# A change to a kernel

A Trainium2 kernel in raw Bass. Each change is traced through the code before it is run; then its result is given, and at the end why.

## The inputs

The reference program's inputs, by name, type and shape:

~~~text
L0_attn_x: float32 [16, 256, 128]
L0_attn_W_attn: float32 [128, 384]
L0_attn_b_attn: float32 [384]
L0_attn_W_proj: float32 [128, 128]
L0_attn_b_proj: float32 [128]
L0_attn_bias_table: float32 [32, 16]
L0_ffn_base_w: float32 [128, 128]
L0_ffn_base_b: float32 [128]
L0_ffn_lora_A: float32 [128, 8]
L0_ffn_lora_B: float32 [8, 8, 128]
L0_ffn_router_w: float32 [8, 128]
L0_ffn_router_b: float32 [8]
L1_attn_Wq: float32 [512, 128]
L1_attn_Wk: float32 [512, 128]
L1_attn_Wv: float32 [1024, 128]
L1_attn_Wg: float32 [1024, 128]
L1_attn_Wo: float32 [128, 1024]
L1_attn_gn_weight: float32 [1024]
L1_attn_gn_bias: float32 [1024]
L1_ffn_router_w: float32 [16, 128]
L1_ffn_bias: float32 [16]
L1_ffn_gate_w: float32 [16, 128, 128]
L1_ffn_up_w: float32 [16, 128, 128]
L1_ffn_down_w: float32 [16, 128, 128]
L1_ffn_sh_gate_w: float32 [128, 256]
L1_ffn_sh_up_w: float32 [128, 256]
L1_ffn_sh_down_w: float32 [256, 128]
~~~

## The kernel

This version passes the check below. Parts that the changes do not touch are left out, as marked.

~~~python
from contextlib import ExitStack
import concourse.bass as bass
from concourse import mybir
P = 128
F32 = mybir.dt.float32
F32R = mybir.dt.float32r
BF16 = mybir.dt.bfloat16
ALU = mybir.AluOpType
ACT = mybir.ActivationFunctionType
AX = mybir.AxisListType
BATCHES, T, C = 16, 256, 128
TILES = BATCHES * T // P
# ... lines 13 to 21 left out
    most = max(lead for lead, _ in stages)
    assert most <= units
    for step in range(-most, 0):
        for lead, emit in stages:
# ... lines 26 to 33 left out
        for lead, emit in stages:
# ... lines 35 to 49 left out
        first = taken[0]
# ... lines 51 to 59 left out
def ffn_lora_phase(nc, tag, banks, used, x_res, ident, neg_half, w, background, x_first=None, x_rest=None, split=None):
    U = 4
    with ExitStack() as ctx:
        def sb(name, shape, dt=F32):
            return ctx.enter_context(nc.sbuf_tensor(f"{tag}_{name}", shape, dt))
        bank = bank_taker(banks)
        def sem(name):
            return new_sem(nc, used, f"{tag}_{name}")
# ... lines 68 to 79 left out
        gate = sb("gate", [P, 2, GROUP, LORA_E], BF16)
# ... lines 81 to 85 left out
        ps_o = bank([LORA_ROWS + 1, 2, GT])
# ... lines 87 to 92 left out
        om_transposed, omT_ready, y_ready, x_updated = sem("om_transposed"), sem("omT_ready"), sem("y_ready"), sem("x_updated")
        block = ctx.enter_context(nc.Block())
        def count(it, u, back=0):
            return it * U + (u + 1 - back)
        def wait_free(engine, semaphore, value):
            if not isinstance(value, int) or value > 0:
                engine.wait_ge(semaphore, value)
# ... lines 100 to 123 left out
            def normalise(it, u):
                p = u % 2
                xg = x_group(it, u)
                dve.wait_ge(rstd_done, count(it, u))
                wait_free(dve, xn_transposed, count(it, u, 2))
                for j in range(GROUP):
                    last = dve.tensor_scalar(xn[:, p, j, :], xg[:, j, :], mv[:, p, j, 0:1], rstd[:, p, j:j + 1],
                                             ALU.subtract, ALU.mult)
                last.then_inc(xn_ready, 1)
# ... lines 133 to 255 left out
def moe_phase(nc, tag, banks, used, x_res, ident, neg_half, w, slots, y_rows, background, split=None, finish=None):
    with ExitStack() as ctx:
        def sb(name, shape, dt=F32):
            return ctx.enter_context(nc.sbuf_tensor(f"{tag}_{name}", shape, dt))
# ... lines 260 to 265 left out
        def sb(name, shape, dt=F32):
            return ctx.enter_context(nc.sbuf_tensor(f"{tag}_{name}", shape, dt))
        bank = bank_taker(banks)
        def sem(name):
            return new_sem(nc, used, f"{tag}_{name}")
# ... lines 271 to 276 left out
        rows = sb("rows", [P, TILES, ROW])
        x_hi = sb("x_hi", [P, GROUPS, GT], F32R)
        x_lo = sb("x_lo", [P, GROUPS, GT], F32R)
# ... lines 280 to 287 left out
        first = sb("first", [P, SG])
# ... lines 289 to 327 left out
        ps_a, ps_y = bank([P, 512]), bank([P, GT])
# ... lines 329 to 337 left out
        x_hi_ready, x_split, logits_ready, score_ready = sem("x_hi_ready"), sem("x_split"), sem("logits_ready"), sem("score_ready")
# ... lines 339 to 341 left out
        hu_ready, gated_ready, act_ready, act_transposed = sem("hu_ready"), sem("gated_ready"), sem("act_ready"), sem("act_transposed")
        actT_ready, down_done, shared_added = sem("actT_ready"), sem("down_done"), sem("shared_added")
        block = ctx.enter_context(nc.Block())
        def wait_free(engine, semaphore, value):
            if value > 0:
                engine.wait_ge(semaphore, value)
# ... lines 348 to 394 left out
                    lambda: dve.tensor_tensor(biased[:, :, :], score[:, :, :], w["bias"][:, :].unsqueeze(1).to_broadcast([P, SEG, MOE_E]), ALU.add),
# ... lines 396 to 569 left out
            def normalise(g):
                act.wait_ge(shift_done, g + 1)
                for j in range(g * GROUP, (g + 1) * GROUP):
                    last = act.activation(rows[:, j, 0:C], x_res[:, j, :], ACT.Identity, bias=shift[:, j:j + 1], scale=rstd[:, j:j + 1])
                last.then_inc(xn_ready, 1)
# ... lines 575 to 687 left out
        def sb(name, shape, dt=F32):
            return ctx.enter_context(nc.sbuf_tensor(f"{tag}_{name}", shape, dt))
        bank = bank_taker(banks)
        def sem(name):
            return new_sem(nc, used, f"{tag}_{name}")
        taken = sb("taken", [P, RB, ROW])
        x_hi = sb("block_x_hi", [P, 2, P], F32R)
        x_lo = sb("block_x_lo", [P, 2, P], F32R)
# ... lines 696 to 699 left out
        back = sb("back", [P, TILES, C])
        ps_h, ps_u, ps_a = bank([P, 2, 512]), bank([P, 2, 512]), bank([P, 2, 512])
        ps_x, ps_y = bank([P, 512])[:, 0:P], bank([P, 512])[:, 0:C]
# ... lines 703 to 705 left out
        x_transposed, x_hi_ready, x_split = sem("block_transposed"), sem("block_hi_ready"), sem("block_split")
        h_ready, u_ready, gated_ready, act_ready = sem("block_h_ready"), sem("block_u_ready"), sem("block_gated_ready"), sem("block_act_ready")
        act_transposed, actT_by_act, actT_by_dve = sem("block_act_transposed"), sem("actT_by_act"), sem("actT_by_dve")
        down_done, y_copied, x_updated = sem("block_down_done"), sem("y_copied"), sem("x_updated")
        block = ctx.enter_context(nc.Block())
        def wait_free(engine, semaphore, value):
            if value > 0:
                engine.wait_ge(semaphore, value)
# ... lines 714 to 850 left out
BATCH_TILES = T // P
HEAD_GROUPS = HEADS // 4
SLOTS = 4
WIDTH = 3 * P
NUM_BUCKETS, MAX_DISTANCE = 32, 128
MASKED = -1.0e30
def attention_phase(nc, tag, banks, used, x_res, ident, neg_half, w, background):
    GU = 2
    U = GU * HEADS
    Z, PR = 4, 8
    SCALE = HEAD_D ** -0.5
    with ExitStack() as ctx:
        def sb(name, shape, dt=F32):
            return ctx.enter_context(nc.sbuf_tensor(f"{tag}_{name}", shape, dt))
        bank = bank_taker(banks)
        def sem(name):
            return new_sem(nc, used, f"{tag}_{name}")
# ... lines 868 to 873 left out
        x_hi, x_lo = sb("x_hi", [P, GU, T], F32R), sb("x_lo", [P, GU, T], F32R)
# ... lines 875 to 885 left out
        ps_s, ps_p = bank([P, 2, 512]), bank([P, 2, 512])
        ps_qk, ps_av, ps_heads = bank([P, 2, T]), bank([P, 512])[:, 0:T], bank([P, 512])
        ps_heads = ps_heads[:, 0:T].rearrange("p (j i d) -> p j i d", j=BATCH_TILES, d=32)
        ps_f = bank([P, 512])
        ps_x = ps_v = ps_yT = ps_out = ps_f[:, 0:T]
        ones_set = sem("ones_set")
        stats_done, aggr_done, eps_added, rstd_done, xn_ready = (sem(n) for n in ("stats_done", "aggr_done", "eps_added", "rstd_done", "xn_ready"))
        xn_transposed, xnT_ready, v_projected, v_ready = (sem(n) for n in ("xn_transposed", "xnT_ready", "v_projected", "v_ready"))
        qk_projected, qk_copied, qk_hi_done, stack_ready = (sem(n) for n in ("qk_projected", "qk_copied", "qk_hi_done", "stack_ready"))
        scores_ready, biased_done, shifted0, shifted1 = (sem(n) for n in ("scores_ready", "biased_done", "shifted0", "shifted1"))
        z_transposed, prob_ready, av_done, avT_ready, inv_done, y_ready = (sem(n) for n in ("z_transposed", "prob_ready", "av_done", "avT_ready", "inv_done", "y_ready"))
        heads_transposed = sem("heads_transposed")
        x_hi_ready, x_split, x_biased = sem("x_hi_ready"), sem("x_split"), sem("x_biased")
        y_transposed, yT_ready, out_ready, x_updated = (sem(n) for n in ("y_transposed", "yT_ready", "out_ready", "x_updated"))
        block = ctx.enter_context(nc.Block())
        def unit(it, k, back=0):
            return it * U + (k + 1 - back)
        def seq(it, k, back=0):
            return it * GU + (k // HEADS + 1 - back)
        def wait_free(engine, semaphore, value):
            if not isinstance(value, int) or value > 0:
                engine.wait_ge(semaphore, value)
        def per_seq(at, emit):
            def stage(it, k):
                if k % HEADS == at:
                    emit(it, k)
            return stage
# ... lines 913 to 917 left out
            def stage(it, k):
                if k % 4 == 3:
                    emit(it, k)
            return stage
        def fours(it, k, back=0):
            return it * (U // 4) + (k // 4 + 1 - back)
        def hg_count(it, k, hg, back=0):
# ... lines 925 to 943 left out
            def normalise(it, k):
                p = k // HEADS % GU
                xs = x_seq(it, k)
                dve.wait_ge(rstd_done, seq(it, k))
                wait_free(dve, xn_transposed, seq(it, k, 1))
                for j in range(BATCH_TILES):
                    last = dve.tensor_scalar(xn[:, j, :], xs[:, j, :], mv[:, p, j, 0:1], rstd[:, p, j:j + 1],
                                             ALU.subtract, ALU.mult)
                last.then_inc(xn_ready, 1)
# ... lines 953 to 1061 left out
        def _(pe):
# ... lines 1063 to 1068 left out
            def project_v(it, k):
                p = k // HEADS % GU
                pe.wait_ge(xnT_ready, seq(it, k))
                for j in range(BATCH_TILES):
                    last = pe.matmul(ps_v[:, j * C:(j + 1) * C], xnT[:, p, j * P:(j + 1) * P], w["v_w"][:, :], start=True, stop=True)
                last.then_inc(v_projected, 1)
            def project_qk(it, k, hg):
                p = k // HEADS % GU
                if hg == 0:
                    pe.wait_ge(x_split, seq(it, k))
                wait_free(pe, qk_copied, hg_count(it, k, hg, 1))
                for i in range(2):
                    w_hi, w_lo = w["qk_hi"][:, i, hg, :], w["qk_lo"][:, i, hg, :]
                    pe.matmul(ps_qk[:, i, :], w_hi, x_hi[:, p, :], start=True, stop=False)
                    pe.matmul(ps_qk[:, i, :], w_hi, x_lo[:, p, :], start=False, stop=False)
                    last = pe.matmul(ps_qk[:, i, :], w_lo, x_hi[:, p, :], start=False, stop=True)
                last.then_inc(qk_projected, 1)
# ... lines 1086 to 1094 left out
            def transpose_z(it, k):
                pe.wait_ge(shifted0, unit(it, k))
                pe.wait_ge(shifted1, unit(it, k))
                wait_free(pe, prob_ready, unit(it, k, 2))
                for j in range(3):
                    last = pe.transpose(ps_p[:, k % 2, j * P:(j + 1) * P], z[:, k % Z, j * P:(j + 1) * P], ident[:, :])
                last.then_inc(z_transposed, 1)
            def attend(it, k):
# ... lines 1103 to 1110 left out
                for i in range(4):
                    pr, rows = prob[:, (k - 3 + i) % PR, :], slice(32 * i, 32 * i + 32)
                    last = pe.matmul(ps_av[rows, P:T], v_aug[:, p, 1, 4 * hg + i, :], pr[:, T:], start=False, stop=True, skip_group_check=True)
                last.then_inc(av_done, 1)
            def transpose_heads(it, k):
                pe.wait_ge(avT_ready, fours(it, k))
                wait_free(pe, y_ready, fours(it, k, 1))
                for j in range(BATCH_TILES):
                    last = pe.transpose(ps_heads[:, j].rearrange("p i d -> p (i d)"), avT[:, k // 4 % 2, j * P:(j + 1) * P], ident[:, :])
                last.then_inc(heads_transposed, 1)
            def transpose_y(it, k):
                pe.wait_ge(y_ready, fours(it, k))
                ahead = seq(it, k, -2)
                pe.wait_ge(v_ready, min(ahead, BATCHES) if isinstance(ahead, int) else ahead)
# ... lines 1125 to 1127 left out
            def project_out(it, k):
                pe.wait_ge(yT_ready, seq(it, k))
                for j in range(BATCH_TILES):
                    last = pe.matmul(ps_out[:, j * C:(j + 1) * C], yT[:, j * P:(j + 1) * P], w["proj_w"][:, :], start=True, stop=True)
                last.then_inc(out_ready, 1)
# ... lines 1133 to 1148 left out
def attention_weights(nc, ctx):
    def sb(name, shape, dt=F32):
        return ctx.enter_context(nc.sbuf_tensor(name, shape, dt))
# ... lines 1152 to 1166 left out
def flip_bias(nc, banks, used, w, weights_loaded, spread):
# ... lines 1168 to 1171 left out
    rows, out = flat(w["reversed_rows"]), flat(w["rel_bias"])
    with nc.Block() as block:
        @block.scalar
        def _(act):
            act.wait_ge(weights_loaded, len(ATTENTION_LOADS) * 16)
            act.mul(w["q_bias"], w["q_bias"], HEAD_D ** -0.5)
            act.copy(flat(w["qk_hi"]), flat(w["qk_w"])).then_inc(hi_done, 1)
            for n in range(0, chunks, 2):
                act.wait_ge(flipped, n + 1)
                act.copy(out[:, n * 512:(n + 1) * 512], ps[:, n, :]).then_inc(done, 1)
# ... lines 1182 to 1190 left out
        @block.tensor
        def _(pe):
            pe.wait_ge(weights_loaded, len(ATTENTION_LOADS) * 16)
            pe.wait_ge(spread, 16)
            for n in range(chunks):
# ... lines 1196 to 1207 stand in the diff
        bank = bank_taker(banks)
        def sem(name):
            return new_sem(nc, used, f"{tag}_{name}")
        stats = sb("stats", [P, 2, BATCH_TILES, 6])
        mv = sb("mv", [P, 2, BATCH_TILES, 2])
        var_eps = sb("var_eps", [P, 2, BATCH_TILES])
# ... lines 1214 to 1296 stand in the diff
                last.then_inc(stats_done, 1)
                dve.wait_ge(stats_done, seq(it, k))
                dve.nop(nofuse=True)
# ... lines 1300 to 1307 stand in the diff
                for j in range(BATCH_TILES):
                    last = dve.tensor_scalar(xn[:, j, :], xs[:, j, :], mv[:, p, j, 0:1], rstd[:, p, j:j + 1],
# ... lines 1310 to 1495 stand in the diff
    inv_freq = f(1.0) / f(10000.0) ** (np.arange(0, RET_D, 2, dtype=f) / f(RET_D))
    freqs = np.arange(T, dtype=f)[:, None] * inv_freq[None]
    emb = np.concatenate([freqs, freqs], axis=1).T
    sign = np.where(np.arange(RET_D) < RET_D // 2, f(-1), f(1))[:, None]
    cos_sin = np.concatenate([np.tile(np.cos(emb), (2, 1)), np.tile(np.sin(emb) * sign, (2, 1))], axis=1)
# ... lines 1501 to 1503 left out
    full = np.where(rel[None] >= 0, np.exp2(np.maximum(rel, 0)[None] * log_gamma[:, None, None]), f(0)) * f(RET_D ** -0.5)
    decay = np.concatenate([full[:, :P, :], full[:, P:, P:]], axis=2)
    return cos_sin.astype(f), decay.transpose(1, 0, 2).reshape(P, RET_H * WIDTH).astype(f)
def retention_weights(nc, ctx):
    def sb(name, shape, dt=F32):
# ... lines 1509 to 1515 stand in the diff
    width = stage.shape[1] // parts
    def on_scalar(act, i):
        at = slice(i * width, (i + 1) * width)
        act.wait_ge(loaded[i], 16)
        act.copy(hi[:, at], stage[:, at]).then_inc(hi_done, 1)
    def on_pool(pool, i):
        at = slice(i * width, (i + 1) * width)
# ... lines 1523 to 1525 left out
def in_last_iteration(engine, iterations, parts, emit):
    def stage(it, k):
        if isinstance(it, int) and it == iterations - 1 and k < parts:
            emit(engine, k)
    return stage
MOE_COLUMNS = 2 * (MOE_E + MOE_SHARED) * MOE_F
MOE_ROUTED = MOE_E * MOE_F
MOE_PARTS, RET_PARTS = 4, 16
def build(nc, d, out):
    with ExitStack() as ctx:
        def sb(name, shape, dt=F32):
            return ctx.enter_context(nc.sbuf_tensor(name, shape, dt))
        def sem(name):
            return ctx.enter_context(nc.semaphore(name))
        banks = ctx.enter_context(nc.psum_tensor("banks", [P, 8, 512], F32))
        x_res = sb("x_res", [P, TILES, C])
        ident = sb("ident", [P, P])
        neg_half = sb("neg_half", [P, 8])
# ... lines 1544 to 1550 left out
        before = sb("before", [P, MOE_G * MOE_G])
# ... lines 1552 to 1565 left out
        gate, up, shared_up = ((moe_hi[:, lo:hi], moe_lo[:, lo:hi]) for lo, hi in
# ... lines 1567 to 1572 left out
        with ExitStack() as attn_ctx:
            attn = attention_weights(nc, attn_ctx)
            with nc.Block() as block:
                @block.sync
                def _(sync):
                    first = FIRST_GROUPS * GROUP
                    sync.dma_start(x_res[:, 0:first, :], x_rows[:, 0:first, :]).then_inc(x_first, 16)
# ... lines 1580 to 1583 left out
                def _(act):
                    act.dma_start(attn["table"][:, :], d["bias_table"]).then_inc(table_loaded, 16)
                    act.dma_start(attn["hot"][:, :], d["bias_hot"]).then_inc(table_loaded, 16)
                    act.dma_start(ident[:, :], d["ident"]).then_inc(first_loaded, 16)
# ... lines 1588 to 1590 left out
                    first = FIRST_GROUPS * GROUP
                    act.dma_start(x_res[:, first:, :], x_rows[:, first:, :]).then_inc(x_rest, 16)
                    act.wait_ge(distances_ready, 1)
                    act.copy(attn["by_distance"][:, :], banks[0:HEADS, 0, :]).then_inc(distances_copied, 1)
# ... lines 1595 to 1619 left out
        with ExitStack() as stage_ctx:
            stage = stage_ctx.enter_context(nc.sbuf_tensor("moe_stage", [P, MOE_COLUMNS], F32))
# ... lines 1622 to 1624 left out
            def load_moe(sync, x_updated):
                for dst, name in moe_loads:
                    sync.dma_start(dst, d[name]).then_inc(moe_loaded, 16)
                for i in range(MOE_PARTS):
                    at = slice(i * MOE_COLUMNS // MOE_PARTS, (i + 1) * MOE_COLUMNS // MOE_PARTS)
                    sync.dma_start(stage[:, at], d["moe_w"][:, at]).then_inc(moe_part_loaded[i], 16)
            split_hi, split_lo = weight_split(nc, used, "moe", stage, moe_hi, moe_lo, moe_part_loaded, MOE_PARTS)
            def split_on_scalar(act, i):
                if i == 0:
                    act.wait_ge(moe_loaded, len(moe_loads) * 16)
                    act.copy(router_hi[:, :], router[:, :]).then_inc(router_split, 1)
# ... lines 1636 to 1644 left out
        with ExitStack() as ret_ctx:
            ret = retention_weights(nc, ret_ctx)
            with ExitStack() as stage_ctx:
                stage = stage_ctx.enter_context(nc.sbuf_tensor("ret_stage", [P, RET_COLUMNS], F32))
                def load_retention(sync):
                    for i in range(RET_PARTS):
                        at = slice(i * RET_COLUMNS // RET_PARTS, (i + 1) * RET_COLUMNS // RET_PARTS)
                        sync.dma_start(stage[:, at], d["ret_w"][:, at]).then_inc(ret_part_loaded[i], 16)
# ... lines 1653 to 1660 left out
        def store_x(sync, x_updated):
            for g in range(GROUPS):
                sync.wait_ge(x_updated, g + 1)
                rows = slice(g * GROUP, (g + 1) * GROUP)
                sync.dma_start(out_rows[:, rows, :], x_res[:, rows, :]).then_inc(out_stored, 16)
            sync.wait_ge(out_stored, GROUPS * 16)
        moe_phase(nc, "moe2", banks, used, x_res, ident, neg_half, moe | filled(1), d["slots"][1], d["y_rows"], lambda sync: None, finish=store_x)
def kernel(**inputs):
# ... lines 1669 to 1671 left out
    def arr(name):
        return np.asarray(inputs[name])
    host = {
# ... lines 1675 to 1686 left out
    host["moe_bias"] = np.tile(arr("L1_ffn_bias")[None], (P, 1))
    host["moe_before"] = np.tile(np.tril(np.ones((MOE_G, MOE_G), np.float32), -1).reshape(1, -1), (P, 1))
# ... lines 1689 to 1694 left out
    host["v_w"] = wa[:, 2 * C:]
    host["qk_bias"] = np.concatenate([stacked(ba[None, i * C:(i + 1) * C]).reshape(HEAD_GROUPS, P).T for i in range(2)], axis=1)
    slot = np.arange(P) // HEAD_D % SLOTS
    host["lo_slots"] = np.stack([slot // 2, slot % 2], axis=1).astype(np.float32)
    host["v_bias"] = np.tile(ba[None, 2 * C:], (P, 1))
    host["proj_w"], host["proj_bias"] = arr("L0_attn_W_proj"), np.tile(arr("L0_attn_b_proj")[None], (P, 1))
    host["bias_table"] = np.concatenate([arr("L0_attn_bias_table"), np.ones((1, HEADS), np.float32)])
    host["bias_hot"] = bucket_one_hot()
# ... lines 1703 to 1709 stand in the diff
    dram = {k: nc.dram_tensor(f"in_{k}", list(v.shape), F32, kind="ExternalInput").ap() for k, v in host.items()}
    out = nc.dram_tensor("out", [TILES * P, C], F32, kind="ExternalOutput").ap()
    dram["scratch"] = nc.dram_tensor("scratch", [HEADS, 2 * T], F32).ap()
    dram["slots"] = [nc.dram_tensor(f"slots{i}", [SLOT_ROWS, ROW], F32).ap() for i in range(2)]
    dram["y_rows"] = nc.dram_tensor("y_rows", [TOKENS + P, C], F32).ap()
    build(nc, dram, out)
    r = run_bass_kernel_spmd(nc, [{f"in_{k}": v for k, v in host.items()}], core_ids=[0])
    return r.results[0]["out"].reshape(BATCHES, T, C)
~~~

## The check

Each version is built for the chip and then run in the instruction-level simulator with its race detector on. The run must end, and the outputs must be finite and agree with the reference within bounds. A version can fail by a data race, a semaphore race, a deadlock, NaN or inf, wrong values, a read of memory that it has not written, or a refusal by the build. The simulator fills memory that was never written with NaN and refuses most reads of bytes that still belong to an earlier tile. The race detector takes semaphore waits and drains, with what follows from them, as order. Queue order serves between TensorE's matmuls and transposes, except in the row-tile case below; on another engine it does not order a compute instruction's write after an earlier compute instruction's read, whatever the distance. It also counts as data races, when nothing orders them, two engines on one PSUM bank and 32-partition quadrant, reads included; two matmuls from different row tiles of one tiling mode into one bank and quadrant; and two Pool instructions in which different Q7 cores both read or both write the same 16 partitions, the cores being counted from each operand's start partition. A wait on an engine's compute instruction covers its earlier compute instructions. Most reads of SBUF or PSUM bytes last written under another tensor's name are refused, padding included.

## Change 1, to the kernel above

~~~diff
--- before.py
+++ after.py
@@ -1196,12 +1196,11 @@
                 pe.matmul(ps[:, n, :], w["flip"][:, :], rows[:, n * 512:(n + 1) * 512], start=True, stop=True).then_inc(flipped, 1)
 RET_H, RET_D, RET_V = 8, 64, 128
 RET_COLUMNS = 2 * RET_H * RET_D + 2 * RET_H * RET_V
-VG_JOBS = 8
+RET_PAIRS = RET_H // 2
 def retention_phase(nc, tag, banks, used, x_res, ident, neg_half, w):
-    GU = 4
-    U = GU * RET_H
-    RING = 4
-    TWINS, PAIRS = 4, 2
+    GU = 2
+    U = GU * RET_PAIRS
+    GATES = 4
     with ExitStack() as ctx:
         def sb(name, shape, dt=F32):
             return ctx.enter_context(nc.sbuf_tensor(f"{tag}_{name}", shape, dt))
@@ -1214,83 +1213,69 @@
         rstd = sb("rstd", [P, 2, BATCH_TILES])
         xn = sb("xn", [P, BATCH_TILES, C])
         x_hi, x_lo = sb("x_hi", [P, 2, T], F32R), sb("x_lo", [P, 2, T], F32R)
-        twins = sb("twins", [P, TWINS, 2, 2, T])
-        turned = sb("turned", [P, 2, 2, T])
-        rotated = sb("rotated", [P, PAIRS, 2, T])
+        twins = sb("twins", [P, 2, 2, 2, T])
+        turned = sb("turned", [P, 2, 2, 2, T])
+        rotated = sb("rotated", [P, 2, 2, T])
         value = sb("value", [P, 2, BATCH_TILES, RET_H, RET_V])
-        gate = sb("gate", [P, 2, BATCH_TILES, RET_H, RET_V])
-        decayed = sb("decayed", [P, 2, WIDTH])
-        head_stats = sb("head_stats", [P, RING, BATCH_TILES, 6])
-        head_mv = sb("head_mv", [P, RING, BATCH_TILES, 2])
-        head_var = sb("head_var", [P, RING, BATCH_TILES])
-        head_rstd = sb("head_rstd", [P, RING, BATCH_TILES])
-        normed = sb("normed", [P, 2, BATCH_TILES, RET_V])
-        head_shift = sb("head_shift", [P, RING, BATCH_TILES])
-        weighted = sb("weighted", [P, RING, BATCH_TILES, RET_V])
-        affine = sb("affine", [P, 2, BATCH_TILES, RET_V])
-        zT = sb("zT", [P, BATCH_TILES, RET_H, P])
-        ps_r, ps_s, ps_o = bank([P, 2, 512]), bank([P, 2, 512]), bank([P, 2, 512])
-        ps_g = bank([P, 512])
-        ps_f = bank([P, 512])
-        ps_x = ps_out = ps_f[:, 0:T]
+        gate = sb("gate", [P, GATES, 2, T])
+        decayed = sb("decayed", [P, 2, 2, WIDTH])
+        head_stats = sb("head_stats", [P, 2, 4, 6])
+        head_mv = sb("head_mv", [P, 2, 4, 2])
+        head_var = sb("head_var", [P, 2, 4])
+        head_rstd = sb("head_rstd", [P, 2, 4])
+        head_shift = sb("head_shift", [P, 2, 4])
+        normed = sb("normed", [P, 2, 4, RET_V])
+        affine = sb("affine", [P, 2, 2, T])
+        z = sb("z", [P, 2, 2, T])
+        ps_a, ps_b, ps_s = bank([P, 512]), bank([P, 512]), bank([P, 2, 512])
+        ps_o, ps_z = bank([P, 2, 512]), bank([P, 512])
+        ps_out = bank([P, 512])[:, 0:T]
+        ps_x = ps_b[:, 0:T]
         stats_done, aggr_done, eps_added, rstd_done, xn_ready = (sem(n) for n in ("stats_done", "aggr_done", "eps_added", "rstd_done", "xn_ready"))
         xn_transposed, x_hi_ready, x_split = sem("xn_transposed"), sem("x_hi_ready"), sem("x_split")
-        plain_ready, swapped_even, swapped_odd = sem("plain_ready"), sem("swapped_even"), sem("swapped_odd")
-        swapped = (swapped_even, swapped_odd)
-        rot_projected, turned_ready, rotated_ready = sem("rot_projected"), sem("turned_ready"), sem("rotated_ready")
-        vg_projected, vg_ready = sem("vg_projected"), sem("vg_ready")
+        qk_projected, plain_ready, turned_ready, rotated_ready = (sem(n) for n in ("qk_projected", "plain_ready", "turned_ready", "rotated_ready"))
+        swapped = [sem("swapped0"), sem("swapped1")]
+        v_projected, value_ready, gate_projected, gate_ready = (sem(n) for n in ("v_projected", "value_ready", "gate_projected", "gate_ready"))
         scores_ready, decayed_ready, heads_ready = sem("scores_ready"), sem("decayed_ready"), sem("heads_ready")
         head_stats_done, head_aggr_done, head_eps_added, head_rstd_done = (sem(n) for n in ("head_stats_done", "head_aggr_done", "head_eps_added", "head_rstd_done"))
-        head_shift_done = sem("head_shift_done")
-        normed_ready, weighted_done, affine_ready, gated_ready = (sem(n) for n in ("normed_ready", "weighted_done", "affine_ready", "gated_ready"))
-        z_transposed, zT_ready, out_ready, x_updated = (sem(n) for n in ("z_transposed", "zT_ready", "out_ready", "x_updated"))
+        head_shift_done, normed_ready, normed_transposed, affine_ready = (sem(n) for n in ("head_shift_done", "normed_ready", "normed_transposed", "affine_ready"))
+        z_ready, out_added, x_updated = sem("z_ready"), sem("out_added"), sem("x_updated")
         block = ctx.enter_context(nc.Block())
-        def unit(it, k, back=0):
+        def pair(it, k, back=0):
             return it * U + (k + 1 - back)
         def seq(it, k, back=0):
-            return it * GU + (k // RET_H + 1 - back)
+            return it * GU + (k // RET_PAIRS + 1 - back)
         def wait_free(engine, semaphore, value):
             if not isinstance(value, int) or value > 0:
                 engine.wait_ge(semaphore, value)
+        def wait_ahead(engine, semaphore, value, most):
+            engine.wait_ge(semaphore, min(value, most) if isinstance(value, int) else value)
         def per_seq(at, emit):
             def stage(it, k):
-                if k % RET_H == at:
+                if k % RET_PAIRS == at:
                     emit(it, k)
             return stage
-        def pieces(tile, emit):
-            def stage(it, k):
-                if k % 4 == 3:
-                    emit(it, k, tile)
-            return stage
-        def piece(it, k, tile, back=0):
-            return (it * (U // 4) + k // 4) * BATCH_TILES + (tile + 1 - back)
         def x_seq(it, k):
-            return x_res[:, bass.ds((it * GU + k // RET_H) * BATCH_TILES, BATCH_TILES), :]
+            return x_res[:, bass.ds((it * GU + k // RET_PAIRS) * BATCH_TILES, BATCH_TILES), :]
         def swaps(it, k, back=0):
-            return (it * (U // 4) + k // 4 + 1 - back) * 4 * 16
+            return (it * (U // 2) + k // 2 + 1 - back) * 4 * 16
+        PAIRS_IN_ALL = BATCHES * RET_PAIRS
         @block.sync
         def _(sync):
             def swap_halves(it, k):
-                r, half = k // 2 % TWINS, RET_D // 2
-                sync.wait_ge(plain_ready, unit(it, k))
-                wait_free(sync, swapped[k // 2 % 2], swaps(it, k, 1))
+                r, half = k % 2, RET_D // 2
+                sync.wait_ge(plain_ready, pair(it, k))
+                wait_free(sync, swapped[r], swaps(it, k, 1))
                 for to, at in ((0, half), (half, 0)):
                     for head in range(2):
                         src = slice(head * RET_D + at, head * RET_D + at + half)
                         dst = slice(head * RET_D + to, head * RET_D + to + half)
-                        sync.dma_start(twins[dst, r, 1], twins[src, r, 0]).then_inc(swapped[k // 2 % 2], 16)
-            def per_pair(emit):
-                def stage(it, k):
-                    if k % 2 == 1:
-                        emit(it, k)
-                return stage
-            software_pipeline(sync, BATCHES // GU, U, [
-                (16, per_pair(swap_halves))])
+                        sync.dma_start(twins[dst, r, 1], twins[src, r, 0]).then_inc(swapped[r], 16)
+            software_pipeline(sync, BATCHES // GU, U, [(5, swap_halves)])
         @block.vector
         def _(dve):
-            dve.nop(nofuse=True).then_inc(x_updated, 1)
             def layernorm(it, k):
-                p = k // RET_H % 2
+                p = k // RET_PAIRS % 2
                 xs = x_seq(it, k)
                 for j in range(BATCH_TILES):
                     last = dve.bn_stats(stats[:, p, j, :], xs[:, j, :])
@@ -1300,8 +1285,8 @@
                 for j in range(BATCH_TILES):
                     last = dve.bn_aggr(mv[:, p, j, :], stats[:, p, j, :])
                 last.then_inc(aggr_done, 1)
-            def normalise(it, k):
-                p = k // RET_H % 2
+            def normalise_x(it, k):
+                p = k // RET_PAIRS % 2
                 xs = x_seq(it, k)
                 dve.wait_ge(rstd_done, seq(it, k))
                 wait_free(dve, xn_transposed, seq(it, k, 1))
@@ -1310,186 +1295,185 @@
                                              ALU.subtract, ALU.mult)
                 last.then_inc(xn_ready, 1)
             def split_x(it, k):
-                p = k // RET_H % 2
+                p = k // RET_PAIRS % 2
                 dve.wait_ge(x_hi_ready, seq(it, k))
                 dve.tensor_tensor(x_lo[:, p, :], ps_x, x_hi[:, p, :].bitcast(F32), ALU.subtract).then_inc(x_split, 1)
             def turn(it, k):
-                dve.wait_ge(swapped[k // 2 % 2], swaps(it, k))
-                wait_free(dve, rotated_ready, unit(it, k, 2))
-                dve.tensor_tensor(turned[:, k % 2], twins[:, k // 2 % TWINS, :, k % 2, :], w["cos_sin"][:, :, :], ALU.mult).then_inc(turned_ready, 1)
+                shape = [P, 2, 2, T]
+                dve.wait_ge(swapped[k % 2], swaps(it, k))
+                wait_free(dve, rotated_ready, pair(it, k, 2))
+                dve.tensor_tensor(turned[:, k % 2], twins[:, k % 2], w["cos_sin"][:, :, :].unsqueeze(2).to_broadcast(shape), ALU.mult).then_inc(turned_ready, 1)
             def decay(it, k):
-                dve.wait_ge(scores_ready, unit(it, k))
-                wait_free(dve, heads_ready, unit(it, k, 2))
-                dve.tensor_tensor(decayed[:, k % 2, :], ps_s[:, k % 2, 0:WIDTH], w["decay"][:, k % RET_H, :],
-                                  ALU.mult).then_inc(decayed_ready, 1)
+                h = k % RET_PAIRS * 2
+                dve.wait_ge(scores_ready, pair(it, k))
+                wait_free(dve, heads_ready, pair(it, k, 2))
+                dve.tensor_tensor(decayed[:, k % 2], ps_s[:, :, 0:WIDTH], w["decay"][:, h:h + 2, :], ALU.mult).then_inc(decayed_ready, 1)
             def head_statistics(it, k):
-                r = k % RING
-                dve.wait_ge(heads_ready, unit(it, k))
-                for j in range(BATCH_TILES):
-                    last = dve.bn_stats(head_stats[:, r, j, :], ps_o[:, k % 2, j * RET_V:(j + 1) * RET_V])
+                r = k % 2
+                dve.wait_ge(heads_ready, pair(it, k))
+                for i in range(4):
+                    last = dve.bn_stats(head_stats[:, r, i, :], ps_o[:, r, i * RET_V:(i + 1) * RET_V])
                 last.then_inc(head_stats_done, 1)
-                dve.wait_ge(head_stats_done, unit(it, k))
+                dve.wait_ge(head_stats_done, pair(it, k))
                 dve.nop(nofuse=True)
-                for j in range(BATCH_TILES):
-                    last = dve.bn_aggr(head_mv[:, r, j, :], head_stats[:, r, j, :])
+                for i in range(4):
+                    last = dve.bn_aggr(head_mv[:, r, i, :], head_stats[:, r, i, :])
                 last.then_inc(head_aggr_done, 1)
             def shift_of_head(it, k):
-                r = k % RING
-                dve.wait_ge(head_rstd_done, unit(it, k))
+                r = k % 2
+                dve.wait_ge(head_rstd_done, pair(it, k))
                 dve.scalar_tensor_tensor(head_shift[:, r, :], head_mv[:, r, :, 0], -1.0, head_rstd[:, r, :], ALU.mult, ALU.mult).then_inc(head_shift_done, 1)
-            def gate_head(it, k):
-                p, h = k // RET_H % 2, k % RET_H
-                dve.wait_ge(weighted_done, unit(it, k))
-                dve.tensor_tensor(affine[:, k % 2], weighted[:, k % RING], w["gn_bias"][:, h, :].unsqueeze(1).to_broadcast([P, BATCH_TILES, RET_V]),
-                                  ALU.add).then_inc(affine_ready, 1)
-                dve.wait_ge(affine_ready, unit(it, k))
-                if h % 4 == 0:
-                    dve.wait_ge(vg_ready, (it * GU + k // RET_H) * VG_JOBS + 6 + 2 * (h // 4))
-                dve.tensor_tensor(gate[:, p, :, h, :], affine[:, k % 2], gate[:, p, :, h, :], ALU.mult).then_inc(gated_ready, 1)
+            def gate_heads(it, k):
+                dve.wait_ge(affine_ready, pair(it, k))
+                dve.wait_ge(gate_ready, pair(it, k))
+                wait_free(dve, out_added, pair(it, k, 2))
+                dve.tensor_tensor(z[:, k % 2], affine[:, k % 2], gate[:, k % GATES], ALU.mult).then_inc(z_ready, 1)
             def residual(it, k):
-                dve.wait_ge(out_ready, seq(it, k, -1))
+                dve.wait_ge(out_added, pair(it, k))
                 xs = x_seq(it, k).rearrange("p j c -> p (j c)")
                 dve.tensor_tensor(xs, ps_out, xs, ALU.add).then_inc(x_updated, 1)
             software_pipeline(dve, BATCHES // GU, U, [
-                (12, turn), (19, per_seq(0, normalise)), (10, decay), (18, per_seq(0, split_x)),
-                (25, per_seq(0, layernorm)), (0, per_seq(RET_H - 1, residual)), (8, shift_of_head), (9, head_statistics),
-                (6, gate_head)])
+                (1, shift_of_head), (3, decay), (6, per_seq(0, split_x)), (4, turn), (2, head_statistics), (1, gate_heads),
+                (0, per_seq(RET_PAIRS - 1, residual)), (7, per_seq(0, normalise_x)), (8, per_seq(0, layernorm))])
         @block.gpsimd
         def _(pool):
             def inverse_std(it, k):
-                p = k // RET_H % 2
+                p = k // RET_PAIRS % 2
                 pool.wait_ge(aggr_done, seq(it, k))
                 pool.nop(nofuse=True)
                 pool.tensor_scalar(var_eps[:, p, :], mv[:, p, :, 1], LN_EPS, None, ALU.add).then_inc(eps_added, 1)
                 pool.wait_ge(eps_added, seq(it, k))
                 pool.tensor_tensor(rstd[:, p, :], var_eps[:, p, :], neg_half[:, 0:BATCH_TILES], ALU.pow).then_inc(rstd_done, 1)
             def rotate(it, k):
-                pool.wait_ge(turned_ready, unit(it, k))
-                wait_free(pool, scores_ready, unit(it, k // 2 * 2 + 1, 2 * PAIRS))
-                pool.tensor_tensor(rotated[:, k // 2 % PAIRS, k % 2, :], turned[:, k % 2, 0, :], turned[:, k % 2, 1, :],
-                                   ALU.add).then_inc(rotated_ready, 1)
+                pool.wait_ge(turned_ready, pair(it, k))
+                wait_free(pool, scores_ready, pair(it, k, 2))
+                pool.tensor_tensor(rotated[:, k % 2], turned[:, k % 2, 0], turned[:, k % 2, 1], ALU.add).then_inc(rotated_ready, 1)
             def inverse_head_std(it, k):
-                r = k % RING
-                pool.wait_ge(head_aggr_done, unit(it, k))
+                r = k % 2
+                pool.wait_ge(head_aggr_done, pair(it, k))
                 pool.nop(nofuse=True)
                 pool.tensor_scalar(head_var[:, r, :], head_mv[:, r, :, 1], LN_EPS, None, ALU.add).then_inc(head_eps_added, 1)
-                pool.wait_ge(head_eps_added, unit(it, k))
-                pool.tensor_tensor(head_rstd[:, r, :], head_var[:, r, :], neg_half[:, 0:BATCH_TILES], ALU.pow).then_inc(head_rstd_done, 1)
-            def weigh_head(it, k):
-                h = k % RET_H
-                pool.wait_ge(normed_ready, unit(it, k))
-                wait_free(pool, gated_ready, unit(it, k, RING))
-                pool.tensor_tensor(weighted[:, k % RING], normed[:, k % 2], w["gn_weight"][:, h, :].unsqueeze(1).to_broadcast([P, BATCH_TILES, RET_V]),
-                                   ALU.mult).then_inc(weighted_done, 1)
+                pool.wait_ge(head_eps_added, pair(it, k))
+                pool.tensor_tensor(head_rstd[:, r, :], head_var[:, r, :], neg_half[:, 0:4], ALU.pow).then_inc(head_rstd_done, 1)
             software_pipeline(pool, BATCHES // GU, U, [
-                (9, inverse_head_std), (25, per_seq(0, inverse_std)), (13, rotate), (8, weigh_head)])
+                (4, rotate), (2, inverse_head_std), (8, per_seq(0, inverse_std))])
         @block.scalar
         def _(act):
             def copy_x_hi(it, k):
                 act.wait_ge(xn_transposed, seq(it, k))
-                wait_free(act, vg_projected, (it * GU + k // RET_H - 1) * VG_JOBS)
-                act.copy(x_hi[:, k // RET_H % 2, :], ps_x).then_inc(x_hi_ready, 1)
+                wait_free(act, gate_projected, (it * GU + k // RET_PAIRS - 1) * RET_PAIRS)
+                act.copy(x_hi[:, k // RET_PAIRS % 2, :], ps_x).then_inc(x_hi_ready, 1)
             def copy_plain(it, k):
-                act.wait_ge(rot_projected, unit(it, k))
-                wait_free(act, turned_ready, unit(it, k // 2 * 2 + 1, 2 * TWINS))
-                act.copy(twins[:, k // 2 % TWINS, 0, k % 2, :], ps_r[:, k % 2, 0:T]).then_inc(plain_ready, 1)
-            def copy_vg(it, k):
-                p, n = k // RET_H % 2, k % RET_H
-                tile, half = n % 2, n // 2 % 2
-                act.wait_ge(vg_projected, unit(it, k))
-                if n < 4:
-                    wait_free(act, heads_ready, (it * GU + k // RET_H - 1) * RET_H)
-                    dst, func = value, ACT.Copy
-                else:
-                    wait_free(act, z_transposed, (it * GU + k // RET_H - 1) * 2 * BATCH_TILES + 1)
-                    dst, func = gate, ACT.Silu
-                act.activation(dst[:, p, tile, 4 * half:4 * half + 4, :].rearrange("p h v -> p (h v)"), ps_g[:, :], func).then_inc(vg_ready, 1)
-            def normalise_head(it, k):
-                r = k % RING
-                act.wait_ge(head_shift_done, unit(it, k))
-                wait_free(act, weighted_done, unit(it, k, 2))
-                for j in range(BATCH_TILES):
-                    last = act.activation(normed[:, k % 2, j, :], ps_o[:, k % 2, j * RET_V:(j + 1) * RET_V], ACT.Identity,
-                                          bias=head_shift[:, r, j:j + 1], scale=head_rstd[:, r, j:j + 1])
+                act.wait_ge(qk_projected, pair(it, k))
+                wait_free(act, turned_ready, pair(it, k, 2))
+                act.copy(twins[:, k % 2, 0].rearrange("p i t -> p (i t)"), ps_a[:, :]).then_inc(plain_ready, 1)
+            def copy_value(it, k):
+                p, n = k // RET_PAIRS % 2, k % RET_PAIRS
+                tile, half = n % 2, n // 2
+                act.wait_ge(v_projected, pair(it, k))
+                wait_free(act, heads_ready, (it * GU + k // RET_PAIRS - 1) * RET_PAIRS)
+                act.copy(value[:, p, tile, 4 * half:4 * half + 4, :].rearrange("p h v -> p (h v)"), ps_b[:, :]).then_inc(value_ready, 1)
+            def silu_gate(it, k):
+                act.wait_ge(gate_projected, pair(it, k))
+                wait_free(act, z_ready, pair(it, k, GATES))
+                act.activation(gate[:, k % GATES].rearrange("p i t -> p (i t)"), ps_a[:, :], ACT.Silu).then_inc(gate_ready, 1)
+            def normalise_heads(it, k):
+                r = k % 2
+                act.wait_ge(head_shift_done, pair(it, k))
+                wait_free(act, normed_transposed, pair(it, k, 2))
+                for i in range(4):
+                    last = act.activation(normed[:, r, i, :], ps_o[:, r, i * RET_V:(i + 1) * RET_V], ACT.Identity,
+                                          bias=head_shift[:, r, i:i + 1], scale=head_rstd[:, r, i:i + 1])
                 last.then_inc(normed_ready, 1)
-            def copy_zT(it, k, tile):
-                act.wait_ge(z_transposed, piece(it, k, tile, -1))
-                half = k // 4 % 2
-                if half == 0 and tile == 0:
-                    act.wait_ge(out_ready, seq(it, k))
-                act.copy(zT[:, tile, 4 * half:4 * half + 4, :].rearrange("p h t -> p (h t)"), ps_f[:, :]).then_inc(zT_ready, 1)
+            def scale_heads(it, k):
+                h = k % RET_PAIRS * 2
+                act.wait_ge(normed_transposed, pair(it, k))
+                wait_free(act, z_ready, pair(it, k, 2))
+                for i in range(2):
+                    last = act.activation(affine[:, k % 2, i, :], ps_z[:, i * T:(i + 1) * T], ACT.Identity,
+                                          bias=w["gn_bias"][:, h + i:h + i + 1], scale=w["gn_weight"][:, h + i:h + i + 1])
+                last.then_inc(affine_ready, 1)
             software_pipeline(act, BATCHES // GU, U, [
-                (18, per_seq(0, copy_x_hi)), (16, copy_plain), (8, normalise_head), (12, copy_vg),
-                (4, pieces(0, copy_zT)), (3, pieces(1, copy_zT))])
+                (1, normalise_heads), (6, per_seq(0, copy_x_hi)), (5, copy_plain), (5, copy_value), (1, scale_heads), (3, silu_gate)])
         @block.tensor
         def _(pe):
-            pe.nop(nofuse=True).then_inc(z_transposed, 1)
-            pe.nop(nofuse=True).then_inc(out_ready, 1)
+            def three_pass(out, lhs, rhs):
+                (l_hi, l_lo), (r_hi, r_lo) = lhs, rhs
+                pe.matmul(out, l_hi, r_hi, start=True, stop=False)
+                pe.matmul(out, l_hi, r_lo, start=False, stop=False)
+                return pe.matmul(out, l_lo, r_hi, start=False, stop=True)
+            def weights(column, width):
+                return [part[:, column:column + width] for part in w["projections"]]
             def transpose_x(it, k):
                 pe.wait_ge(xn_ready, seq(it, k))
-                wait_free(pe, zT_ready, (it * GU + k // RET_H - 2) * 4)
+                wait_free(pe, value_ready, pair(it, k, 2))
                 for j in range(BATCH_TILES):
                     last = pe.transpose(ps_x[:, j * P:(j + 1) * P], xn[:, j, :], ident[:, :])
                 last.then_inc(xn_transposed, 1)
-            def project_rotary(it, k):
-                p, n = k // RET_H % 2, k % RET_H
+            def project_qk(it, k):
+                p, n = k // RET_PAIRS % 2, k % RET_PAIRS
                 if n == 0:
                     pe.wait_ge(x_split, seq(it, k))
-                wait_free(pe, plain_ready, unit(it, k, 2))
-                column = (n % 2) * RET_H * RET_D + n // 2 * P
-                w_hi, w_lo = (part[:, column:column + P] for part in w["projections"])
-                out = ps_r[:, k % 2, 0:T]
-                pe.matmul(out, w_hi, x_hi[:, p, :], start=True, stop=False)
-                pe.matmul(out, w_hi, x_lo[:, p, :], start=False, stop=False)
-                pe.matmul(out, w_lo, x_hi[:, p, :], start=False, stop=True).then_inc(rot_projected, 1)
-            def project_vg(it, k):
-                p, n = k // RET_H % 2, k % RET_H
-                tile, half = n % 2, n // 2 % 2
-                column = 2 * RET_H * RET_D + (n // 4) * RET_H * RET_V + half * 512
-                w_hi, w_lo = (part[:, column:column + 512] for part in w["projections"])
-                hi, lo = (part[:, p, tile * P:(tile + 1) * P] for part in (x_hi, x_lo))
-                wait_free(pe, vg_ready, unit(it, k, 1))
-                pe.matmul(ps_g[:, :], hi, w_hi, start=True, stop=False)
-                pe.matmul(ps_g[:, :], hi, w_lo, start=False, stop=False)
-                pe.matmul(ps_g[:, :], lo, w_hi, start=False, stop=True).then_inc(vg_projected, 1)
+                wait_free(pe, gate_ready, pair(it, k, 3))
+                for i in range(2):
+                    last = three_pass(ps_a[:, i * T:(i + 1) * T], weights(i * RET_H * RET_D + n * P, P), (x_hi[:, p, :], x_lo[:, p, :]))
+                last.then_inc(qk_projected, 1)
+            def project_v(it, k):
+                p, n = k // RET_PAIRS % 2, k % RET_PAIRS
+                tile, half = n % 2, n // 2
+                at = slice(tile * P, (tile + 1) * P)
+                wait_free(pe, value_ready, pair(it, k, 1))
+                if n == RET_PAIRS - 1:
+                    wait_ahead(pe, x_split, seq(it, k, -1), BATCHES)
+                three_pass(ps_b[:, :], (x_hi[:, p, at], x_lo[:, p, at]), weights(2 * RET_H * RET_D + half * 512, 512)).then_inc(v_projected, 1)
+            def project_gate(it, k):
+                p, n = k // RET_PAIRS % 2, k % RET_PAIRS
+                wait_ahead(pe, plain_ready, pair(it, k, -2), PAIRS_IN_ALL)
+                for i in range(2):
+                    column = 2 * RET_H * RET_D + RET_H * RET_V + (2 * n + i) * RET_V
+                    last = three_pass(ps_a[:, i * T:(i + 1) * T], weights(column, RET_V), (x_hi[:, p, :], x_lo[:, p, :]))
+                last.then_inc(gate_projected, 1)
             def scores(it, k):
-                r, rows = k // 2 % PAIRS, slice(RET_D * (k % 2), RET_D * (k % 2) + RET_D)
-                pe.wait_ge(rotated_ready, unit(it, k // 2 * 2 + 1))
-                wait_free(pe, decayed_ready, unit(it, k, 2))
-                q, kk = rotated[rows, r, 0, :], rotated[rows, r, 1, :]
-                pe.matmul(ps_s[:, k % 2, 0:T], kk[:, 0:P], q, start=True, stop=True)
-                pe.matmul(ps_s[:, k % 2, T:WIDTH], kk[:, P:T], q[:, P:T], start=True, stop=True).then_inc(scores_ready, 1)
+                pe.wait_ge(rotated_ready, pair(it, k))
+                wait_free(pe, decayed_ready, pair(it, k, 1))
+                q, kk = rotated[:, k % 2, 0, :], rotated[:, k % 2, 1, :]
+                heads = [slice(i * RET_D, (i + 1) * RET_D) for i in range(2)]
+                for i, rows in enumerate(heads):
+                    pe.matmul(ps_s[:, i, 0:T], kk[rows, 0:P], q[rows, :], start=True, stop=True)
+                for i, rows in enumerate(heads):
+                    last = pe.matmul(ps_s[:, i, T:WIDTH], kk[rows, P:T], q[rows, P:T], start=True, stop=True)
+                last.then_inc(scores_ready, 1)
             def retain(it, k):
-                p, h = k // RET_H % 2, k % RET_H
-                pe.wait_ge(decayed_ready, unit(it, k))
-                if h % 4 == 0:
-                    pe.wait_ge(vg_ready, (it * GU + k // RET_H) * VG_JOBS + 2 + 2 * (h // 4))
-                wait_free(pe, normed_ready, unit(it, k, 2))
-                s, out = decayed[:, k % 2, :], ps_o[:, k % 2, :]
-                pe.matmul(out[:, 0:RET_V], s[:, 0:P], value[:, p, 0, h, :], start=True, stop=True)
-                pe.matmul(out[:, RET_V:2 * RET_V], s[:, P:T], value[:, p, 0, h, :], start=True, stop=False)
-                pe.matmul(out[:, RET_V:2 * RET_V], s[:, T:], value[:, p, 1, h, :], start=False, stop=True).then_inc(heads_ready, 1)
-            def transpose_z(it, k, tile):
-                pe.wait_ge(gated_ready, unit(it, k))
-                first = k % RET_H == 3 and tile == 0
-                if first:
-                    pe.wait_ge(x_updated, seq(it, k))
-                else:
-                    pe.wait_ge(zT_ready, piece(it, k, tile, 1))
+                p, n = k // RET_PAIRS % 2, k % RET_PAIRS
+                pe.wait_ge(decayed_ready, pair(it, k))
+                if n % 2 == 0:
+                    pe.wait_ge(value_ready, (it * GU + k // RET_PAIRS) * RET_PAIRS + n + 2)
+                wait_free(pe, normed_ready, pair(it, k, 2))
+                for i in range(2):
+                    s, out, h = decayed[:, k % 2, i, :], ps_o[:, k % 2, i * T:(i + 1) * T], 2 * n + i
+                    pe.matmul(out[:, 0:RET_V], s[:, 0:P], value[:, p, 0, h, :], start=True, stop=True)
+                    pe.matmul(out[:, RET_V:2 * RET_V], s[:, P:T], value[:, p, 0, h, :], start=True, stop=False)
+                    last = pe.matmul(out[:, RET_V:2 * RET_V], s[:, T:], value[:, p, 1, h, :], start=False, stop=True)
+                last.then_inc(heads_ready, 1)
+            def transpose_heads(it, k):
+                pe.wait_ge(normed_ready, pair(it, k))
+                wait_free(pe, affine_ready, pair(it, k, 1))
                 for i in range(4):
-                    last = pe.transpose(ps_f[:, i * P:(i + 1) * P], gate[:, k // RET_H % 2, tile, k % RET_H - 3 + i, :], ident[:, :])
-                last.then_inc(z_transposed, 1)
+                    last = pe.transpose(ps_z[:, i * P:(i + 1) * P], normed[:, k % 2, i, :], ident[:, :])
+                last.then_inc(normed_transposed, 1)
             def project_out(it, k):
-                pe.wait_ge(zT_ready, piece(it, k, 1))
-                ahead = seq(it, k, -3)
-                pe.wait_ge(x_split, min(ahead, BATCHES) if isinstance(ahead, int) else ahead)
-                for j in range(BATCH_TILES):
-                    for h in range(RET_H):
-                        last = pe.matmul(ps_out[:, j * P:(j + 1) * P], zT[:, j, h, :], w["out_w"][:, h, :], start=(h == 0), stop=(h == RET_H - 1))
-                last.then_inc(out_ready, 1)
+                n = k % RET_PAIRS
+                pe.wait_ge(z_ready, pair(it, k))
+                if n == 0:
+                    wait_free(pe, x_updated, seq(it, k, 1))
+                for i in range(2):
+                    for j in range(BATCH_TILES):
+                        last = pe.matmul(ps_out[:, j * P:(j + 1) * P], z[:, k % 2, i, j * P:(j + 1) * P], w["out_w"][:, 2 * n + i, :],
+                                         start=(n == 0 and i == 0 and j == 0), stop=(n == RET_PAIRS - 1 and i == 1), skip_group_check=True)
+                last.then_inc(out_added, 1)
             software_pipeline(pe, BATCHES // GU, U, [
-                (10, scores), (18, per_seq(0, transpose_x)), (2, pieces(1, transpose_z)), (17, project_rotary),
-                (0, per_seq(RET_H - 1, project_out)), (9, retain), (3, pieces(0, transpose_z)), (12, project_vg)])
+                (6, per_seq(0, transpose_x)), (3, scores), (5, project_qk), (2, retain), (5, project_v), (1, transpose_heads),
+                (3, project_gate), (0, project_out)])
 def retention_tables():
     import numpy as np
     f = np.float32
@@ -1509,7 +1493,7 @@
         return ctx.enter_context(nc.sbuf_tensor(name, shape, dt))
     return dict(projections=(sb("ret_hi", [P, RET_COLUMNS], F32R), sb("ret_lo", [P, RET_COLUMNS], F32R)), out_w=sb("ret_out_w", [P, RET_H, C]),
                 cos_sin=sb("ret_cos_sin", [P, 2, T]), decay=sb("ret_decay", [P, RET_H, WIDTH]),
-                gn_weight=sb("ret_gn_weight", [P, RET_H, RET_V]), gn_bias=sb("ret_gn_bias", [P, RET_H, RET_V]))
+                gn_weight=sb("ret_gn_weight", [RET_V, RET_H]), gn_bias=sb("ret_gn_bias", [RET_V, RET_H]))
 RETENTION_LOADS = ("out_w", "cos_sin", "decay", "gn_weight", "gn_bias")
 def weight_split(nc, used, tag, stage, hi, lo, loaded, parts):
     hi_done = new_sem(nc, used, f"{tag}_hi_done")
@@ -1703,7 +1687,7 @@
     host["flip"] = np.eye(P, dtype=np.float32)[::-1]
     host["ret_w"] = np.concatenate([arr("L1_attn_Wq"), arr("L1_attn_Wk"), arr("L1_attn_Wv"), arr("L1_attn_Wg")]).T
     host["ret_out_w"] = arr("L1_attn_Wo").reshape(C, RET_H, RET_V).transpose(2, 1, 0).reshape(RET_V, RET_H * C)
-    host["ret_gn_weight"], host["ret_gn_bias"] = (np.tile(arr(n)[None], (P, 1)) for n in ("L1_attn_gn_weight", "L1_attn_gn_bias"))
+    host["ret_gn_weight"], host["ret_gn_bias"] = (arr(n).reshape(RET_H, RET_V).T for n in ("L1_attn_gn_weight", "L1_attn_gn_bias"))
     host["ret_cos_sin"], host["ret_decay"] = retention_tables()
     host = {k: np.ascontiguousarray(v) for k, v in host.items()}
     nc = bacc.Bacc("TRN2", target_bir_lowering=False, num_devices=1)
~~~

### Trace

1. Hunks in order.
- Constants: `RET_PAIRS` = 4, `GU = 2`, `U = 8`, `GATES = 4`.
- Buffers: two-slot `twins`, `turned`, `rotated`, `decayed`; `gate` in four slots; new `affine` and `z`; `weighted` and `zT` go.
- Banks: `ps_a`, `ps_b` (aliased by `ps_x`), `ps_s` (2), `ps_o` (2), `ps_z`, `ps_out`.
- Semaphores: a pair-based set; the seeding nops on `x_updated`, `z_transposed` and `out_ready` go.
- Sync: swap at lead 5, slot `k % 2`.
- DVE, Pool, ACT, PE: stages rewritten per pair of heads.
- Weights: `gn_weight` and `gn_bias` become `[RET_V, RET_H]`, with host arrays transposed to match.

2. Space. Banks are 1+1+2+2+1+1 = 8, exactly the eight available. In SBUF, `gate` falls from 16 KiB to 8 KiB per partition and `twins` from 16 to 8, while `turned` and `decayed` grow by 4 and 3; growth is no concern. The largest lead is 8 and U is 8, so `assert most <= units` holds.

3. Layout. `ps_o[:, r, i*V]` has i = 2·head + tile. The transposes put i at column i·128 of `ps_z`, so head i sits at `i*T:(i+1)*T`, with v on partitions. `w["gn_bias"][:, h + i:h + i + 1]` is then a [P, 1] scalar over v, and the host's `reshape(RET_H, RET_V).T` agrees. The gate is projected with weights stationary and also has v on partitions. The load that fills these two tensors stands in left-out lines.

4. Is the accumulation in `ps_out` sound? Only n=0, i=0, j=0 has `start`. That clears the whole bank's bits, so j=1's first matmul overwrites and later ones add. The Trainium skill, page "PSUM — Partial Sum Buffer", names this idiom of one `first_mm` and disjoint columns. The next sequence's n=0 waits for `x_updated` at `seq(it, k, 1)`: 0 for the first, 1 for the second. With the seeding nop gone, that count is right.

5. Row tiles in `scores`. Rows 0:64 write bank i=0 and rows 64:128 write bank i=1, in both loops. No bank receives matmuls from two row tiles. The wait `decayed_ready` at `pair(it, k, 1)` frees both banks.

6. Sharing of `ps_b`. At step s, PE emits `transpose_x(s+6)` and then `project_v(s+5)`. For unit 4 (s = -2), the transpose waits `value_ready >= 3`, so unit 2 has been copied, the last one projected. Then `project_v(3)` has n == 3 and waits `x_split >= 2`, so both readers of `ps_x` are done. At the start, `transpose_x(0)` is at s = -6, and `project_qk(0)` waits `x_split >= 1` before `project_v(0)`. This bank closes, prologue included.

7. Sharing of `ps_a`, middle trip. PE order per step is `project_qk(s+5)`, then `project_gate(s+3)`. Take s = 3: `project_qk(8)` waits `gate_ready >= 6`, meaning unit 5, whose gate was projected at s = 2. `project_gate(6)` waits `plain_ready >= 9`, meaning unit 8. So in steady state each write follows the last reader. At the end, `min(value, 64)` caps the plain wait properly.

8. Sharing of `ps_a`, first trips. Does the same pair of waits hold before any gate has been projected?
- s = -5: `project_qk(0)` waits `x_split >= 1`; the gate wait is `pair(0,0,3)` = -2, skipped. It writes `ps_a` and sets `qk_projected` to 1. The gate unit is -2, so it is not emitted. `project_v(0)` has `value_ready` at 0, skipped.
- s = -4: no transpose (unit 2) and no scores (unit -1). `project_qk(1)` has n = 1, so there is no `x_split` wait; its gate wait is `pair(0,1,3)` = 0 + 1 + 1 - 3 = -1, and `if not isinstance(value, int) or value > 0` drops it. It writes `ps_a` again.

The reader of unit 0 is ACT's `act.copy(twins[:, k % 2, 0]..., ps_a[:, :])` after `qk_projected >= 1`, which increments `plain_ready`. PE's only wait on `plain_ready` is in `project_gate`, first emitted at s = -3.

9. Could another wait order it indirectly? Between `project_qk(0)` and `project_qk(1)`, PE issues only `project_v(0)`, which waits for nothing. `project_v(1)` waits `value_ready >= 1`, which would cover ACT's earlier `copy_plain(0)`, but it stands after `project_qk(1)` in step -4. So nothing puts the copy of unit 0 before the second write. PE may overwrite all 512 columns while ACT reads the bank, and the accesses are on one bank and the same quadrants.

10. At s = -3, `project_qk(2)` has gate wait `pair(0,2,3)` = 0, skipped too. `scores(0)` before it waits `rotated_ready >= 1`, which reaches only plain copy 0; `project_v(1)`'s wait reached only value copy 0. Copy 1 is unordered with it as well. At s = -2, `project_qk(3)` waits `gate_ready >= 1`, and order is restored. The prologue lines are partly left out, but `range(-most, 0)` and the leads show this order, and no line there can know of `plain_ready`.

11. Deadlock, briefly. At step s, `project_v(s+5)` may need split_x(s+6). In the same step DVE reaches it after `shift_of_head(s+1)`, fed at s-1, and `decay(s+3)`, fed by `scores(s+3)`, which stands earlier on PE. ACT's `copy_x_hi(s+6)` comes after `normalise_heads(s+1)`, whose shift is DVE's first stage. `project_gate(s+3)` needs plain copy s+5, and ACT gets there before `silu_gate`. `gate_heads(s+1)` needs `scale_heads(s+1)`, after `transpose_heads(s+1)`. No cycle appears.

12. Other slots. `copy_plain` waits turned u-2, and the swap waits `plain_ready`, so the swap's writes into `twins` slot r are covered. `rotated` waits scores u-2, and `decayed` waits heads u-2. `x_hi` of sequence q waits for all gates through sequence q-2. The broadcast of `cos_sin` has three free dimensions, equal in shape to both the other input and the output.

13. Weighing. The pipeline's steady state is ordered, but during its fill the wait on `gate_ready` stands in for one on `plain_ready` and is dropped for units 1 and 2. That leaves TensorE's write of `ps_a` unordered with ScalarE's read. Wrong values could follow on some schedules, but the missing order exists on every schedule. The forecast is a data race on `ps_a` in the prologue.

Verdict before the run: it fails with a data race (chance of passing: 6 in 100).

### Result

The version failed with a data race.

~~~text
PsumBankConflict: PSUM bank conflict (core 0): Activation READ(banks) and the earlier PE WRITE(banks) both use PSUM bank 0, partitions 0-31, and nothing orders them: the earlier instruction is PE instruction #4252 and engine Activation is only synchronized with PE instructions through #4243.
Prior Instruction I-13965 :  PE Matmult out=[dt.float32@banks_set+256:[[4096, 128], [1, 256]]] in=[dt.float32r@ret_x_hi_set:[[512, 128], [1, 256]], dt.float32r@ret_lo_set+640:[[3072, 128], [1, 128]]] start_tensor_calc=False stop_tensor_calc=True tile_size=(128, 128) tile_position=(0, 0)  update:S[ret_qk_projected]++1
Current Instruction I-13585 : ACT TensorCopy wait:S[ret_qk_projected]>=1 out=[dt.float32@ret_twins_set:[[2048, 128], [1, 512]]] in=[dt.float32@banks_set:[[4096, 128], [1, 512]]]  update:S[ret_plain_ready]++1
~~~

## Trying a fix

Step 8 found this. The message's PE write at `banks_set+256`, weights at `ret_lo_set+640`, is the `i = 1` half of `project_qk(1)`. Its ACT read, waiting `ret_qk_projected` >= 1, is `copy_plain(0)`. `project_qk` must itself wait for the previous plain copy, covering step 10's unit 2 too.

~~~diff
--- before.py
+++ after.py
@@ -1415,4 +1415,5 @@
                 if n == 0:
                     pe.wait_ge(x_split, seq(it, k))
+                wait_free(pe, plain_ready, pair(it, k, 1))
                 wait_free(pe, gate_ready, pair(it, k, 3))
                 for i in range(2):
~~~

Unit u now waits for u plain copies, so units 1 and 2 follow the reads of units 0 and 1. Once gates run, `project_gate(u - 3)` has already waited for the same count, so the new wait can close no cycle there. In the prologue `copy_plain(u - 1)` needs only earlier work. The draining gates are covered by `normed_ready`, set after the previous `silu_gate`. The risk left is a hidden fault in the rewritten stages or unprinted loads. Chance of passing: 87 in 100.

The patched version passed the check.

The run confirms that one `plain_ready` wait in `project_qk` is enough here; the patched version was not run on a chip. It cures the fault and keeps the change. Only units 1 and 2 gain order, giving up the overlap with the preceding copy that was the race; from unit 3 on, `project_gate` has already waited for the same count. The drain passed with no further edit.

## Why change 1 failed

The rule is in the message and in the Trainium skill's page "PSUM — Partial Sum Buffer": two engines on one bank and quadrant need an order, reads included. That page says the hardware does not arbitrate and raises `PSUM_COLLISION`. A chip would be harmed if the accesses overlap, and unit 0's q and k could also be overwritten before they are copied.

Before the change, `project_rotary` had two banks of its own, `ps_r`, and waited for `plain_ready` at `unit(it, k, 2)`; `ps_g` was separate, under `vg_ready`.

The trace in hindsight. Steps 8 to 10 decided it, with the right pair, values and dropped waits.

Step 1 calls `affine` new, but the diff only reshapes it; `z` is new. Step 7 is right that "`min(value, 64)` caps the plain wait properly", but it does not show what orders the last gates. For units 62 and 63 the capped value is 64, a wait on plain copies only, and no `project_qk` follows to wait on the preceding gate's SiLU. By the printed stage order, `transpose_heads` of unit 60 stands before `project_gate` of unit 62 and waits `normed_ready` >= 61, which follows the SiLU of unit 61 on ACT, so that write is ordered anyway; one unit later the same holds for unit 63. The patched version adds no wait there and passed, which agrees with this. Steps 8 to 10 rest partly on left-out lines of `software_pipeline`, and the message's instruction count supports the order in steps 8 and 9: #4252 is nine after #4243, which fits the three matmuls of `project_v(0)` and the six of `project_qk(1)`. The message does not show step 10's race of unit 2, which rests on the code alone.

To carry over. When two producers share one PSUM bank and each relies on the other's wait to protect its readers, evaluate those waits for the units of the pipeline's fill and drain, where one producer is absent and the wait is dropped or capped.
